# A change to a kernel

A Trainium2 kernel in raw Bass. Each change is traced through the code before it is run; then its result is given, and at the end why.

## The inputs

The reference program's inputs, by name, type and shape:

~~~text
x: float32 [512, 1024]
src: int32 [8192]
dst: int32 [8192]
L0_gnn_W_hh: float32 [2048, 1024]
L0_gnn_b_hh: float32 [1024]
L0_gnn_W_oo: float32 [2048, 1024]
L0_gnn_b_oo: float32 [1024]
L0_gnn_W_ho: float32 [2048, 1024]
L0_gnn_b_ho: float32 [1024]
L0_gnn_W_a: float32 [1024, 1]
L0_gnn_b_a: float32 [1]
L0_gnn_W_hn: float32 [2048, 1024]
L0_gnn_b_hn: float32 [1024]
L0_gnn_W_on: float32 [2048, 1024]
L0_gnn_b_on: float32 [1024]
L1_gnn_W: float32 [1024, 1024]
L1_gnn_b: float32 [1024]
~~~

## The kernel

This version passes the check below. Parts that the changes do not touch are left out, as marked.

~~~python
from contextlib import ExitStack
import concourse.bass as bass
from concourse import mybir
P = 128
FB = 512
KB = 1024
ALU = mybir.AluOpType
ACT = mybir.ActivationFunctionType
AX = mybir.AxisListType
F32 = mybir.dt.float32
F32R = mybir.dt.float32r
U16 = mybir.dt.uint16
# ... lines 13 to 19 left out
BIG = 1e30
def gnn_kernel(nc, x, src, dst, W_hh, b_hh, W_oo, b_oo, W_ho, b_ho, W_a, b_a,
               W_hn, b_hn, W_on, b_on, W1, b1, out):
    N, D = x.shape
    E = src.shape[0]
    NM = N // P
    KT = D // P
    NN = D // FB
    ET = E // P
    T_HH, T_OO = E_HH // P, E_OO // P
    T_HO = ET - T_HH - T_OO
    EARLY = T_HH + T_OO
    assert NM == 4 and KT == 8 and NN == 2 and N == FB and NH == P
    with ExitStack() as ctx:
        def sem(name):
            return ctx.enter_context(nc.semaphore(name))
# ... lines 36 to 38 left out
        def sb(name, shape, dt, size=None, over=None, shift=0):
            width = mybir.dt.size(dt)
            for n in shape[1:]:
                width *= n
            if over is None:
                off = at.get("end", BASE)
                at["end"] = off + -(-(size or width) // 32) * 32
            else:
                off = at[over] + shift
            at[name] = off
            return nc.alloc_sbuf_tensor_at(name, shape, dt, offset=off)
        actT_h = sb("actT_h", [P, KT, N], F32R)
        actT_l = sb("actT_l", [P, KT, N], F32R)
        hrow = sb("hrow", [P, NM, D], F32)
# ... lines 53 to 56 left out
        GB = 8
        gath = sb("gath", [P, GB, D], F32)
        logit_d = sb("logit_d", [P, 3, NM, N], F32)
        count_d = sb("count_d", [P, 3, NM, N], U16)
        OS = 4
        G, TC = 8, 7
        topsum = sb("topsum", [P, NM, D], F32)
        onehot = sb("onehot", [P, OS, 4, N], BF16, over="topsum")
        stage = sb("stage", [P, 4, FB], F32)
        bias2 = sb("bias2", [P, 2, D], F32)
# ... lines 67 to 72 stand in the diff
        span = sb("span", [ET, 2], F32)
        span_b = sb("span_b", [ET, 2], F32)
        base = sb("base", [ET, 1], F32)
        code = sb("code", [ET, 1], F32)
        GROUPS = {g: -(-ET // g) for g in (G, TC)}
        pow8 = sb("pow8", [1, G, G + 3], F32)
        code_row = sb("code_row", [1, ET + G], F32)
        code_w = sb("code_w", [1, ET + G], F32)
        pack_f = sb("pack_f", [1, G + 3], F32)
        pack_i = {g: sb(f"pack{g}_i", [1, GROUPS[g]], I32) for g in (G, TC)}
        node_f = sb("node_f", [P, ET, 3], F32)
        tabl_f = sb("tabl_f", [P, ET, 2], F32, over="logit_d", shift=20 * P)
# ... lines 85 to 91 stand in the diff
        ba = sb("ba", [P, 1], F32)
        stats = sb("stats", [P, NM, 2, 6], F32)
        mv = sb("mv", [P, NM, 2], F32)
        rstd = sb("rstd", [P, NM], F32)
        mx3 = sb("mx3", [P, 3, NM], F32)
# ... lines 97 to 99 left out
        den = sb("den", [P, NM], F32)
        rden = sb("rden", [P, NM], F32)
# ... lines 102 to 107 left out
        dinv = sb("dinv", [P, NM], F32)
        wrow = sb("wrow", [P, NM], F32)
        assert at["end"] <= nc.sbuf_usable_end
        hrow_h = sb("hrow_h", [P, NM, D], F32R, over="gath")
        hrow_l = sb("hrow_l", [P, NM, D], F32R, over="gath", shift=4 * NM * D)
# ... lines 113 to 119 stand in the diff
        ps = ctx.enter_context(nc.psum_tensor("ps", [P, 8, FB], F32))
        tab_a = nc.dram_tensor("tab_a", [3 * N, D], F32).ap()
        tab_b = nc.dram_tensor("tab_b", [3 * N, D], F32).ap()
        top_d = nc.dram_tensor("top_d", [N, D], F32).ap()
        s_x = [sem(f"x_loaded{m}") for m in range(NM)]
# ... lines 125 to 128 left out
        s_raw = [sem(f"raw_loaded{i}") for i in range(RAW)]
        s_high = sem("w_high_ready")
        s_low = sem("w_low_ready")
        s_slot = sem("w_slots_free")
        s_bank = sem("table_banks_done")
# ... lines 134 to 139 stand in the diff
        s_v = sem("vector_chain")
        s_rsin = sem("rsqrt_input")
        s_root = sem("square_roots")
        s_h = sem("h_rows")
        s_norm = sem("h_normed")
        s_tp = sem("transposed_banks")
# ... lines 146 to 150 left out
        s_ga = [sem(f"gathered_src{i}") for i in range(GB)]
        s_g = [sem(f"gathered{i}") for i in range(GB)]
        s_cdone = sem("counts_ready")
        s_ccopy = sem("counts_copied")
        s_edge = sem("gather_slots_free")
        s_stg = sem("index_staged")
        s_seen = sem("index_seen")
        s_oh = sem("onehots_ready")
        s_ohu = sem("onehot_slots_free")
        s_kind = sem("kind_counted")
# ... lines 161 to 166 stand in the diff
        s_hr_l = sem("rows_low")
        s_xr = [sem(f"residual_loaded{m}") for m in range(NM)]
        s_updbank = sem("last_update_banks")
        s_bsum = sem("update_summed")
# ... lines 171 to 175 left out
        s_outst = [sem(f"out_stored{i}") for i in range(2 * NM)]
        def passes(hi, lo, mh, ml):
            return ((hi, mh), (hi, ml), (lo, mh))
        block = ctx.enter_context(nc.Block())
# ... lines 180 to 188 stand in the diff
        TP_W1 = TP_Z + KT
        TP_G = TP_W1 + KT
        @block.sync
        def _(sp):
            for m in range(NM):
                sp.dma_start(gath[:, m, :], x[m * P:(m + 1) * P, :]).then_inc(s_x[m], 16)
# ... lines 195 to 197 left out
            for t, (w, _) in enumerate(KINDS):
                with sp.Fori(0, 2) as half:
                    for n in range(NN):
                        for k in range(KT):
                            load(w, half * D, n, (half * NN + n) + t * 2 * NN, k)
            q = CH_EDGE
            for w, row, n, _ in NODE[0] + NODE[1]:
# ... lines 205 to 207 left out
            for n in range(NN):
                sp.wait_ge(s_tp, TP_Z if n == 0 else TP_W1)
                sp.dma_start(w1row[:, :, :], W1[n * FB:(n + 1) * FB, :].rearrange("(o p) i -> p o i", p=P)).then_inc(s_w1row, 16)
            for n in range(NN):
# ... lines 212 to 218 left out
        def _(pool):
            nc.gpsimd.iota(iota_f[:, :], [[1, N]], base=0, channel_multiplier=0,
                           allow_small_or_imprecise_dtypes=True).then_inc(s_gconst, 1)
            nc.gpsimd.memset(zeros_r[:, :], 0.0).then_inc(s_gconst, 1)
            nc.gpsimd.memset(ident[:, :], 0.0).then_inc(s_pool, 1)
# ... lines 224 to 229 stand in the diff
                nc.gpsimd.memset(pow8[:, j, :], float(8 ** j)).then_inc(s_gconst, 1)
            nc.gpsimd.memset(code_row[:, :], 0.0).then_inc(s_gconst, 1)
            nc.gpsimd.memset(ones[:, :], 1.0).then_inc(s_gconst, 1)
            for m in range(NM):
# ... lines 234 to 236 left out
            def bias(place, b):
                pool.dma_start(bias2[:, place, :], b.rearrange("(a d) -> a d", a=1).partition_broadcast(P)).then_inc(s_bias, 16)
            bias(0, b_ho)
            bias(1, b_oo)
            pool.wait_ge(s_idxok, 1)
            def gather_src(q, s, kinds):
                pool.wait_ge(s_edge, q + 1)
                nc.gpsimd.tensor_copy(tabl_s[:, s, :], tabl_i[:, bass.ds(q, 1), :].rearrange("p a b -> p (a b)")).then_inc(s_stg, 1)
                pool.wait_ge(s_stg, q + 1)
                pool.sem_inc(s_seen, 1)
                pool.indirect_dma_start(out=gath[:, s, :], out_offset=None, in_=tab_a[0:kinds * N, :],
                                        in_offset=bass.IndirectOffsetOnAxis(ap=tabl_s[:, s, 0:1], axis=0)).then_inc(s_ga[s], 16)
            def gather_dst(s, u, kinds):
                pool.wait_ge(s_ga[s], u * 16 + 16)
                pool.sem_inc(s_seen, 1)
                pool.indirect_dma_start(out=gath[:, s, :], out_offset=None, in_=tab_b[0:kinds * N, :],
                                        in_offset=bass.IndirectOffsetOnAxis(ap=tabl_s[:, s, 1:2], axis=0),
                                        compute_op=ALU.add).then_inc(s_g[s], 16)
            def tables_landed(kinds):
                for i in range(4):
                    pool.wait_ge(s_st[i], 64 * kinds)
            def gather_run(first, end, kinds, pending=0):
                for q in range(first, end):
                    gather_src(q, q % GB, kinds)
                    if q - LAG >= first - pending:
                        gather_dst((q - LAG) % GB, (q - LAG) // GB, kinds)
            def gather_rest(end, kinds):
# ... lines 264 to 273 stand in the diff
                    gather_dst((s - LAG) % GB, i if s >= LAG else i - 1, 1)
            gather_run(T_HO // GB * GB, T_HO, 1, LAG)
            gather_rest(T_HO, 1)
            tables_landed(2)
            gather_run(T_HO, T_HO + T_OO, 2)
            gather_rest(T_HO + T_OO, 2)
            tables_landed(3)
            for q in range(T_HO + T_OO, ET):
# ... lines 282 to 293 stand in the diff
            for m in range(NM):
                pool.dma_start(hrow[:, m, :], x[m * P:(m + 1) * P, :]).then_inc(s_xr[m], 16)
            pool.wait_ge(s_top, NM)
            bias(0, b1)
# ... lines 298 to 304 left out
            else:
                chunk_done(eng, q)
        SUM_AT = {(6 + i, k): i * TC + k for i in range(6) for k in range(TC)}
        SUM_AT |= {(12, k): 42 + k for k in range(8)}
# ... lines 309 to 315 stand in the diff
            SLOT[q] = k % OS
            SLOT_FREE[q] = OS + user[k % OS] + 1
            user[k % OS] = ET + q
        LAST_OF_KIND = (T_HO - 1, T_HO + T_OO - 1, ET - 1)
        def is_a(q):
            return q // NN % 2 == 0
        @block.scalar
        def _(act):
            for j, e in enumerate((src, dst)):
                rows = e.rearrange("(t p) -> t p", p=P)
                to = 0
                for first, n in ((EARLY, T_HO), (T_HH, T_OO), (0, T_HH)):
# ... lines 328 to 336 left out
            def high(dst, b, count):
                act.wait_ge(s_tp, count)
                nc.scalar.copy(dst, ps[:, b, :]).then_inc(s_th, 1)
            for k in range(KT):
                high(actT_h[:, k, :], k, k + 1)
            def round_w(q, k):
                act.wait_ge(s_raw[k % RAW], (q * (KT // RAW) + k // RAW) * 16 + 16)
                act.wait_ge(s_slot, q * KT + k + 1)
                nc.scalar.copy(ring_h[:, k, :], raw[:, k % RAW, :]).then_inc(s_high, 1)
            def counts(t):
                act.wait_ge(s_cdone, t + 1)
                nc.scalar.copy(count_d[:, t, :, :], ps[:, 0:NM, :]).then_inc(s_ccopy, 1)
            def table(q, m):
                n, r = q % NN, q // 4 * N + m * P
                return (tab_a if is_a(q) else tab_b)[r:r + P, n * FB:(n + 1) * FB]
            def copy_a(q):
                for m in range(NM):
                    bank_done(act, q, m)
                    if q:
                        act.wait_ge(s_st[m], q * 16)
                    nc.scalar.copy(stage[:, m, :], ps[:, NM + m, :]).then_inc(s_copied, 1)
                    act.wait_ge(s_copied, NM + q * NM + m + 1)
                    act.dma_start(table(q, m), stage[:, m, :]).then_inc(s_st[m], 16)
            def store_b(q):
                for m in range(NM):
                    act.wait_ge(s_copied, NM + q * NM + m + 1)
                    act.dma_start(table(q, m), stage[:, m, :]).then_inc(s_st[m], 16)
            top_at = [0]
            def copy_top(c):
                chunk_done(act, CH_EDGE + c)
                for m in NODE[0][c][3]:
                    i = top_at[0]
                    top_at[0] += 1
                    n = NODE[0][c][2]
                    act.wait_ge(s_st[i % 4], 16 * (CH_EDGE + i // 4))
                    nc.scalar.copy(stage[:, i % 4, :], ps[:, NM + m, :]).then_inc(s_copied, 1)
                    act.wait_ge(s_copied, NM + CH_EDGE * NM + i + 1)
                    act.dma_start(top_d[m * P:(m + 1) * P, n * FB:(n + 1) * FB], stage[:, i % 4, :]).then_inc(s_st[i % 4], 16)
            def logit_parts(q):
                act.wait_ge(s_oh, ET + q + 1)
                s = SLOT[q]
                for i in (1, 2, 0):
                    ins = nc.scalar.mul(onehot[:, s, 1 + i, :], onehot[:, s, 1, :], lgs[:, i, q:q + 1])
                ins.then_inc(s_part, 1)
            def rounds(p, end):
                for i in range(p, end):
                    round_w(i // KT, i % KT)
# ... lines 384 to 390 stand in the diff
                        if q > CH_EDGE:
                            copy_top(q - 1 - CH_EDGE)
                        elif is_a(q - 1):
                            copy_a(q - 1)
                    if k == 4 and 0 < q <= CH_EDGE and not is_a(q - 1):
# ... lines 396 to 398 left out
                    if (q, k) == (3, 7):
                        counts(1)
                    if (q, k) == (4, 1):
                        counts(2)
# ... lines 403 to 411 stand in the diff
            act.wait_ge(s_mx, 1)
            for k in range(NM):
                for t in range(3):
# ... lines 415 to 428 stand in the diff
                act.wait_ge(s_slot, q * KT + k + 1)
                nc.scalar.copy(ring_h[:, k, :], ps[:, b, :]).then_inc(s_high, 1)
            for k in range(KT):
                high_w1(q, k, k, TP_Z + k + 1)
# ... lines 433 to 437 left out
                high(actT_h[:, k, :], k, TP_W1 + k + 1)
            for k in range(KT):
                high_w1(q + 1, k, NM + k % NM, TP_G + k + 1)
        @block.tensor
# ... lines 442 to 448 stand in the diff
            nc.tensor.transpose(ps[0:1, 6, 0:ET], code[:, :], ident[0:ET, 0:ET]).then_inc(s_idxT, 1)
            pe.wait_ge(s_spanok, 1)
            def codes(g, size):
                return nc.values_load_multi_w_load_instructions(
                    pack_i[size][0:1, bass.ds(g, 1)], engines=[mybir.EngineType.PE], min_val=0, max_val=8 ** size - 1,
                    skip_runtime_bounds_check_because="the codes are packed on the chip, 3 bits each")[1][0]
            def accumulate(code, t, s, parts):
                lo = code >> (3 * t)
                def block(j):
                    for i in range(parts):
                        mm = nc.tensor.matmul(ps[:, bass.ds((lo + j) & 3, 1), :].rearrange("p a n -> p (a n)"),
                                              onehot[:, s, 1 + i, j * P:(j + 1) * P], onehot[:, s, 0, :],
                                              start=False, stop=False, skip_group_check=True)
                    return mm
                with pe.If((lo & 4) > 0):
                    for j in range(1, NM):
                        block(j)
                block(0).then_inc(s_ohu, 1)
# ... lines 467 to 472 stand in the diff
                mm.then_inc(done, 1)
            pe.wait_ge(s_h, NM)
            for k in range(KT):
                for m in range(NM):
                    mm = nc.tensor.transpose(ps[:, k, m * P:(m + 1) * P], hrow[:, m, k * P:(k + 1) * P], ident[:, :])
                mm.then_inc(s_tp, 1)
            pe.wait_ge(s_tl, TP_H)
            def product(b, pairs):
                for i, (w, v) in enumerate(pairs):
                    mm = nc.tensor.matmul(ps[:, b, :], w, v, start=(i == 0), stop=(i == len(pairs) - 1))
                return mm
            def chunk(q, first, ms, bank_free=None, before=None, after=None, counted=False):
                for k in range(KT):
# ... lines 486 to 488 left out
                    for m in ms:
                        if k == 0 and bank_free:
                            bank_free(m)
                        for i, (w, v) in enumerate(passes(actT_h[:, k, m * P:(m + 1) * P], actT_l[:, k, m * P:(m + 1) * P],
                                                          ring_h[:, k, :], ring_l[:, k, :])):
                            mm = nc.tensor.matmul(ps[:, first + m, :], w, v, start=(k == 0 and i == 0),
                                                  stop=(k == KT - 1 and i == 2))
                        if counted and k == KT - 1 and m < NM - 1:
                            mm.then_inc(s_bank, 1)
                    mm.then_inc(s_slot, 1)
                    if after:
                        after(k)
            def edge_chunk(q, before=None, after=None):
                chunk(q, NM, range(NM), lambda m: pe.wait_ge(s_copied, q * NM + m + 1), before, after, counted=True)
            reg = [None]
            def count_tiles(g0, k):
                if k % 4 == 0:
                    reg[0] = codes(g0 + k // 4, G)
                for j in range(2):
                    t = 2 * k + j
                    pe.wait_ge(s_oh, g0 * G + t + 1)
                    accumulate(reg[0], t % G, t % OS, 1)
            def last_counts(k):
                for j in range(2):
                    t = 2 * k + j
                    q = ET - 2 * G + t
                    if q == T_HO or q == T_HO + T_OO:
                        kind = 1 if q == T_HO else 2
                        pe.wait_ge(s_ccopy, kind)
                        open_banks()
                    if t % G == 0:
                        reg[0] = codes(q // G, G)
                    pe.wait_ge(s_oh, q + 1)
                    accumulate(reg[0], t % G, t % OS, 1)
                    if q + 1 in (T_HO, T_HO + T_OO, ET):
# ... lines 524 to 529 left out
                    reg[0] = codes(i, TC)
                if k < TC:
                    add_logits(i * TC + k, k, k % OS)
            def last_sums(c, k):
                q = SUM_AT.get((c, k))
# ... lines 535 to 542 stand in the diff
                if q in LAST_OF_KIND:
                    close_banks(s_kind)
            open_banks()
            with pe.Fori(0, 3) as c:
                edge_chunk(c, after=lambda k: count_tiles(c * 2, k))
            edge_chunk(3, after=last_counts)
# ... lines 549 to 575 stand in the diff
                        for k in range(NM):
                            mm = nc.tensor.matmul(ps[:, 6, m:m + 1], adj[:, k, m * P:(m + 1) * P], ones[:, :], start=(k == 0), stop=(k == NM - 1))
                    mm.then_inc(s_deg, 1)
                if f == 5:
                    pe.wait_ge(s_dinv, 1)
                    for m in range(NM):
                        for k in range(NM):
                            mm = nc.tensor.matmul(ps[:, 7, m:m + 1], adj[:, k, m * P:(m + 1) * P], dinv[:, k:k + 1], start=(k == 0), stop=(k == NM - 1))
                    mm.then_inc(s_deg, 1)
# ... lines 585 to 587 left out
                product(f, [p for k in range(NM) for p in passes(hrow_h[:, k, c], hrow_l[:, k, c], attT_h[:, k, :], attT_l[:, k, :])]
                        ).then_inc(s_tp, 1)
            pe.wait_ge(s_tl, TP_Z)
            for c, (_, _, n, ms) in enumerate(NODE[1][:3]):
                chunk(q + c, n * NM, ms)
            q += 3
            for m in NODE[1][3][3]:
                for k in range(KT):
                    pe.wait_ge(s_low, RAW + q * KT + k + 1)
                    for i, (w, v) in enumerate(passes(actT_h[:, k, m * P:(m + 1) * P], actT_l[:, k, m * P:(m + 1) * P],
                                                      ring_h[:, k, :], ring_l[:, k, :])):
                        mm = nc.tensor.matmul(ps[:, NM + m, :], w, v, start=(k == 0 and i == 0), stop=(k == KT - 1 and i == 2))
                    if m == NM - 1:
                        mm.then_inc(s_slot, 1)
                    elif k == KT - 1:
                        mm.then_inc(s_updbank, 1)
            q += 1
            def w1_transposed(k, b):
                for o in range(4):
                    mm = nc.tensor.transpose(ps[:, b, o * P:(o + 1) * P], w1row[:, o, k * P:(k + 1) * P], ident[:, :])
                mm.then_inc(s_tp, 1)
# ... lines 609 to 614 left out
            for f in range(KT):
                c = slice(f * P, (f + 1) * P)
                pe.wait_ge(s_low, RAW + q * KT + f + 1)
                product(f, [p for k in range(NM) for p in passes(hrow_h[:, k, c], hrow_l[:, k, c], adj_h[:, k, :], adj_l[:, k, :])]
                        ).then_inc(s_tp, 1)
# ... lines 620 to 630 left out
        def _(dve):
            dve.sem_inc(s_low, RAW)
            dve.sem_inc(s_copied, NM)
            dve.sem_inc(s_edge, GB)
            chain = [0]
            def step(ins):
                chain[0] += 1
                ins.then_inc(s_v, 1)
                dve.wait_ge(s_v, chain[0])
            f32 = lambda ap: ap.bitcast(F32)
            def count_onehots(q, s):
                dve.wait_ge(s_ohu, q + 1)
                c = bass.ds(q, 1)
                nc.vector.tensor_scalar(onehot[:, s, 0, :], iota_f[:, :], node_f[:, c, 0], None, ALU.is_equal)
                nc.vector.tensor_scalar(onehot[:, s, 1, :], iota_f[:, :], node_f[:, c, 2], None, ALU.is_equal).then_inc(s_oh, 1)
            roots = [0]
            def rsqrt(out, val):
# ... lines 648 to 651 left out
                step(nc.vector.reciprocal(out, rs_root[:, :]))
                step(nc.vector.tensor_tensor(rs_t[:, :], out, out, ALU.mult))
                step(nc.vector.tensor_tensor(rs_t[:, :], rs_t[:, :], rs_in[:, :], ALU.mult))
                step(nc.vector.tensor_scalar(rs_t[:, :], rs_t[:, :], -0.5, 1.5, ALU.mult, ALU.add))
                return nc.vector.tensor_tensor(out, out, rs_t[:, :], ALU.mult)
            def row_stats(m, row):
                for i in range(2):
                    ins = nc.vector.bn_stats(stats[:, m, i, :], row[:, i * FB:(i + 1) * FB])
                step(ins)
                step(nc.vector.bn_aggr(mv[:, m, :], stats[:, m, :, :].rearrange("p a b -> p (a b)")))
            def row_scales():
                step(nc.vector.tensor_scalar(var_e[:, :], mv[:, :, 1], EPS, None, ALU.add))
                step(rsqrt(rstd[:, :], var_e[:, :]))
            def norm(m, src_row, dst_row):
                return nc.vector.tensor_scalar(dst_row, src_row, mv[:, m, 0:1], rstd[:, m:m + 1], ALU.subtract, ALU.mult)
            for m in range(NM):
                dve.wait_ge(s_x[m], 16)
                row_stats(m, gath[:, m, :])
            row_scales()
# ... lines 671 to 677 stand in the diff
            step(nc.vector.tensor_scalar(span_b[:, :], span[:, :], float(P), None, ALU.is_ge))
            for b in range(2, NM):
                step(nc.vector.scalar_tensor_tensor(out=span_b[:, :], in0=span[:, :], scalar=float(b * P),
                                                    in1=span_b[:, :], op0=ALU.is_ge, op1=ALU.add))
            step(nc.vector.tensor_scalar(base[:, :], span_b[:, 0:1], float(P), None, ALU.mult))
            step(nc.vector.tensor_tensor(code[:, :], span_b[:, 1:2], span_b[:, 0:1], ALU.is_gt))
            nc.vector.scalar_tensor_tensor(out=code[:, :], in0=code[:, :], scalar=4.0, in1=span_b[:, 0:1], op0=ALU.mult, op1=ALU.add)
            nc.vector.tensor_scalar(rows_f[:, 2, :], rows_f[:, 1, :], base[:, 0:1], None, ALU.subtract).then_inc(s_idxT, 1)
            dve.wait_ge(s_idxT, 2)
            step(nc.vector.tensor_copy(code_row[:, 0:ET], ps[0:1, 6, 0:ET]))
            for g, n in GROUPS.items():
                step(nc.vector.tensor_tensor(code_w[:, 0:g * n].rearrange("p (n t) -> p n t", t=g),
                                             code_row[:, 0:g * n].rearrange("p (n t) -> p n t", t=g),
                                             pow8[:, 0:g, 0:n].rearrange("p t n -> p n t"), ALU.mult))
                step(nc.vector.tensor_reduce(pack_f[:, 0:n], code_w[:, 0:g * n].rearrange("p (n t) -> p n t", t=g), AX.X, ALU.add))
                step(nc.vector.tensor_copy(pack_i[g][:, :], pack_f[:, 0:n]))
            nc.vector.tensor_copy(node_f[:, :, :].rearrange("p t j -> p j t"),
                                  ps[:, 7, 0:3 * ET].rearrange("p (j t) -> p j t", j=3)).then_inc(s_spanok, 1)
            dve.wait_ge(s_spanok, 1)
            for a, b, t in ((0, T_HO, 0), (T_HO, T_HO + T_OO, 1), (T_HO + T_OO, ET, 2)):
                step(nc.vector.tensor_scalar(tabl_f[:, a:b, :], node_f[:, a:b, 0:2], float(t * N), None, ALU.add))
            nc.vector.tensor_copy(tabl_i[:, :, :], tabl_f[:, :, :]).then_inc(s_idxok, 1)
            def low(dst, high, b, count):
                dve.wait_ge(s_th, count)
                nc.vector.tensor_tensor(dst, ps[:, b, :], f32(high), ALU.subtract).then_inc(s_tl, 1)
            for k in range(KT):
                low(actT_l[:, k, :], actT_h[:, k, :], k, k + 1)
            def low_w(q, k):
                dve.wait_ge(s_high, q * KT + k + 1)
                nc.vector.tensor_tensor(ring_l[:, k, :], raw[:, k % RAW, :], f32(ring_h[:, k, :]), ALU.subtract).then_inc(s_low, 1)
            def copy_b(q):
                dve.wait_ge(s_bias, 32 if q < 8 else 48)
                for m in range(NM):
                    bank_done(dve, q, m)
                    dve.wait_ge(s_st[m], q * 16)
                    nc.vector.tensor_tensor(stage[:, m, :], ps[:, NM + m, :], bias2[:, q // 4 % 2, q % NN * FB:(q % NN + 1) * FB],
                                            ALU.add).then_inc(s_copied, 1)
            def edge(q):
                s = q % GB
                dve.wait_ge(s_g[s], q // GB * 16 + 16)
                nc.vector.scalar_tensor_tensor(out=gath[:, s, :], in0=gath[:, s, :], scalar=0.0, in1=wa_b[:, :],
                                               op0=ALU.max, op1=ALU.mult, accum_out=lg[:, q:q + 1]).then_inc(s_edge, 1)
            def split_logits(a, b):
                dve.wait_ge(s_edge, GB + b)
                step(nc.vector.tensor_scalar(lgr[:, a:b], lg[:, a:b], ba[:, 0:1], None, ALU.add))
                for i in range(3):
                    step(nc.vector.tensor_copy(lgp[:, i, a:b], lgr[:, a:b]))
                    if i < 2:
                        step(nc.vector.tensor_tensor(lgr[:, a:b], lgr[:, a:b], lgp[:, i, a:b], ALU.subtract))
                step(nc.vector.tensor_copy(lgs[:, :, a:b], lgp[:, :, a:b]))
            def logit_onehots(q):
                dve.wait_ge(s_ohu, SLOT_FREE[q])
                for j, e in ((0, 0), (1, 2)):
                    ins = nc.vector.tensor_scalar(onehot[:, SLOT[q], j, :], iota_f[:, :], node_f[:, q, e:e + 1], None, ALU.is_equal)
                ins.then_inc(s_oh, 1)
            def inverse_counts(t, k):
# ... lines 734 to 750 stand in the diff
                    for j in range(2):
                        count_onehots(c * 2 * G + 2 * k + j, (2 * k + j) % OS)
            for k in range(KT):
                low_w(3, k)
                for j in range(2):
                    count_onehots(ET - 2 * G + 2 * k + j, (2 * k + j) % OS)
# ... lines 757 to 763 stand in the diff
                sums = [SUM_AT[q, k] for k in range(KT) if (q, k) in SUM_AT]
# ... lines 765 to 787 stand in the diff
            q = CH_EDGE + 4
            for i in range(4):
                dve.wait_ge(s_st[i], 16 * (CH_EDGE + 2))
            def rows_low(m):
                dve.wait_ge(s_hr_h, m + 1)
                nc.vector.tensor_tensor(hrow_l[:, m, :], hrow[:, m, :], f32(hrow_h[:, m, :]), ALU.subtract).then_inc(s_hr_l, 1)
            rows_low(0)
            rows_low(1)
            for k in range(NM):
                for t in range(3):
                    dve.wait_ge(s_exp, 3 * k + t + 1)
                    ins = nc.vector.tensor_tensor_reduce(out=logit_d[:, t, k, :], in0=logit_d[:, t, k, :], in1=count_d[:, t, k, :],
                                                         scale=1.0, scalar=0.0, op0=ALU.mult, op1=ALU.add,
                                                         accum_out=den3[:, k, t:t + 1])
                step(ins)
# ... lines 803 to 811 stand in the diff
                low(attT_l[:, k, :], attT_h[:, k, :], k, TP_H + k + 1)
            step(nc.vector.tensor_tensor(adj[:, :, :], count_d[:, 0, :, :], count_d[:, 1, :, :], ALU.add))
            step(nc.vector.tensor_tensor(adj[:, :, :], adj[:, :, :], count_d[:, 2, :, :], ALU.add))
            for k in range(NM):
                ins = nc.vector.scalar_tensor_tensor(out=adj[:, k, :], in0=iota_f[:, :], scalar=rowid[:, k:k + 1],
                                                     in1=adj[:, k, :], op0=ALU.is_equal, op1=ALU.add)
            ins.then_inc(s_adj, 1)
            for k in range(KT):
                if k == 2:
                    dve.wait_ge(s_deg, 1)
                    rsqrt(dinv[:, :], ps[:, 6, 0:NM]).then_inc(s_dinv, 1)
                if k == 5:
# ... lines 824 to 829 stand in the diff
                dve.wait_ge(s_topl[m], 16)
                dve.wait_ge(s_bias, 16 * 5)
                nc.vector.tensor_tensor(topsum[:, m, :], topsum[:, m, :], bias2[:, 0 if m == 0 else 1, :], ALU.add).then_inc(s_top, 1)
            dve.wait_ge(s_top, NM)
            def update(c):
                _, _, n, ms = NODE[1][c]
                h = slice(n * FB, (n + 1) * FB)
                for j, m in enumerate(ms):
# ... lines 838 to 841 left out
                    nc.vector.tensor_tensor(topsum[:, m, h], topsum[:, m, h], ps[:, n * NM + m, :], ALU.add).then_inc(s_bsum, 1)
                    bsums[0] += 1
                    dve.wait_ge(s_bsum, bsums[0])
                    dve.wait_ge(s_xr[m], 16)
                    step(nc.vector.scalar_tensor_tensor(out=hrow[:, m, h], in0=topsum[:, m, h], scalar=0.0, in1=hrow[:, m, h],
                                                        op0=ALU.max, op1=ALU.add))
                    nc.vector.bn_stats(stats[:, m, n, :], hrow[:, m, h])
# ... lines 849 to 855 stand in the diff
            update(3)
            def low_w1(q, k, b):
                dve.wait_ge(s_high, q * KT + k + 1)
                nc.vector.tensor_tensor(ring_l[:, k, :], ps[:, b, :], f32(ring_h[:, k, :]), ALU.subtract).then_inc(s_low, 1)
            q += 4
            for m in range(NM):
                step(nc.vector.bn_aggr(mv[:, m, :], stats[:, m, :, :].rearrange("p a b -> p (a b)")))
            row_scales()
            step(nc.vector.tensor_tensor(rstd[:, :], rstd[:, :], dinv[:, :], ALU.mult))
# ... lines 865 to 877 left out
            def outputs(n):
                c = slice(n * FB, (n + 1) * FB)
                chunk_done(dve, q + n)
                for m in range(NM):
                    step(nc.vector.scalar_tensor_tensor(out=topsum[:, m, c], in0=bias2[:, 0, c], scalar=wrow[:, m:m + 1],
                                                        in1=ps[:, m, :], op0=ALU.mult, op1=ALU.add))
                    nc.vector.scalar_tensor_tensor(out=topsum[:, m, c], in0=topsum[:, m, c], scalar=dinv[:, m:m + 1],
                                                   in1=hrow[:, m, c], op0=ALU.mult, op1=ALU.add).then_inc(s_out, 1)
# ... lines 886 to 906 left out
~~~

## The check

Each version is built for the chip and then run in the instruction-level simulator with its race detector on. The run must end, and the outputs must be finite and agree with the reference within bounds. A version can fail by a data race, a semaphore race, a deadlock, NaN or inf, wrong values, a read of memory that it has not written, or a refusal by the build. The simulator fills memory that was never written with NaN and refuses most reads of bytes that still belong to an earlier tile.

## Change 1, to the kernel above

~~~diff
--- before.py
+++ after.py
@@ -67,6 +67,7 @@
         wa_b = sb("wa_b", [P, D], F32)
         iota_f = sb("iota_f", [P, N], FP16)
         ident = sb("ident", [P, P], F32)
+        ident_b = sb("ident_b", [P, P], BF16)
         zeros_r = sb("zeros_r", [P, N], BF16)
         rows_i = sb("rows_i", [ET, 2, P], I32, over="logit_d")
         rows_f = sb("rows_f", [ET, 3, P], F32, over="logit_d", shift=8 * P)
@@ -85,7 +86,6 @@
         tabl_i = sb("tabl_i", [P, ET, 2], U32)
         tabl_s = sb("tabl_s", [P, GB, 2], U32)
         lg = sb("lg", [P, ET], F32)
-        lgb = sb("lgb", [P, ET], F32)
         lgr = sb("lgr", [P, ET], F32)
         lgp = sb("lgp", [P, 3, ET], BF16)
         lgs = sb("lgs", [P, 3, ET], F32)
@@ -113,7 +113,9 @@
         w1row = sb("w1row", [P, 4, D], F32, over="logit_d", shift=4 * NM * N)
         attT_h = sb("attT_h", [P, NM, N], F32R, over="logit_d", shift=4 * NM * N)
         attT_l = sb("attT_l", [P, NM, N], F32R, over="logit_d", shift=8 * NM * N)
-        mask = sb("mask", [P, NM, N], F32, over="gath", shift=4 * NM * D)
+        mask_b = [sb("mask_ho", [P, NM, N], BF16, over="logit_d", shift=4 * (2 * NM * N + 2 * N)),
+                  sb("mask_oo", [P, NM, N], BF16, over="bias2", shift=4 * D),
+                  sb("mask_hh", [P, NM, N], BF16, over="bias2")]
         adj = sb("adj", [P, NM, N], F32, over="stage")
         adj_h = sb("adj_h", [P, NM, N], F32R, over="logit_d")
         adj_l = sb("adj_l", [P, NM, N], F32R, over="count_d")
@@ -134,6 +136,7 @@
         s_copied = sem("table_banks_free")
         s_st = [sem(f"stage_stored{i}") for i in range(4)]
         s_topl = [sem(f"top_loaded{m}") for m in range(NM)]
+        s_mask = sem("masks_ready")
         s_part = sem("onehot_parts_ready")
         s_pool = sem("pool_chain")
         s_gconst = sem("consts_made")
@@ -161,6 +164,7 @@
         s_kfree = sem("kind_banks_free")
         s_mx = sem("row_max_ready")
         s_exp = sem("exp_done")
+        s_rden = sem("row_sums_ready")
         s_att = sem("attention_ready")
         s_top = sem("top_banks_free")
         s_hr_h = sem("rows_high")
@@ -180,9 +184,9 @@
         KINDS = ((W_ho, b_ho), (W_oo, b_oo), (W_hh, b_hh))
         TILES = (T_HO, T_OO, T_HH)
         CH_EDGE = 3 * 2 * NN
-        NODE = [[(w, r, n, ms) for w, ms in halves for n in range(NN)]
-                for r, halves in ((0, ((W_on, (1, 2, 3)), (W_hn, (0,)))), (D, ((W_hn, (0,)), (W_on, (1, 2, 3)))))]
-        TOP = [(m, n) for _, _, n, ms in NODE[0] for m in ms]
+        hn, on = (W_hn, (0,)), (W_on, (1, 2, 3))
+        NODE = [[(w, r, n, ms) for (w, ms), n in order]
+                for r, order in ((0, ((on, 0), (hn, 0), (hn, 1), (on, 1))), (D, ((hn, 0), (hn, 1), (on, 0), (on, 1))))]
         TP_H = KT
         TP_ATT = TP_H + NM
         TP_Z = TP_ATT + KT
@@ -224,6 +228,8 @@
             pool.wait_ge(s_pool, 1)
             nc.gpsimd.affine_select(out=ident[:, :], in_=ident[:, :], compare_op=ALU.not_equal, fill=1.0,
                                     base=0, pattern=[[-1, P]], channel_multiplier=1).then_inc(s_gconst, 1)
+            pool.wait_ge(s_gconst, 3)
+            nc.gpsimd.tensor_copy(ident_b[:, :], ident[:, :]).then_inc(s_gconst, 1)
             nc.gpsimd.iota(rowid[:, :], [[P, NM]], base=0, channel_multiplier=1,
                            allow_small_or_imprecise_dtypes=True).then_inc(s_gconst, 1)
             for j in range(G):
@@ -264,10 +270,15 @@
                 for q in range(end - LAG, end):
                     gather_dst(q % GB, q // GB, kinds)
             LAG = 3
+            for i in range(4):
+                pool.wait_ge(s_st[i], 32)
+            for q in range(GB):
+                gather_src(q, q, 1)
             tables_landed(1)
             pool.wait_ge(s_copied, NM + NM * 4)
+            for q in range(GB - LAG):
+                gather_dst(q, 0, 1)
             bias(0, b_hh)
-            gather_run(0, GB, 1)
             with pool.Fori(1, T_HO // GB) as i:
                 for s in range(GB):
                     gather_src(i * GB + s, s, 1)
@@ -282,12 +293,11 @@
                 gather_src(q, q % GB, 3)
             for q in range(T_HO + T_OO, ET):
                 gather_dst(q % GB, q // GB, 3)
-            pool.wait_ge(s_copied, NM + NM * CH_EDGE)
-            bias(0, b_hn)
-            bias(1, b_on)
             pool.wait_ge(s_ohu, OS + 2 * ET)
             for i in range(4):
                 pool.wait_ge(s_st[i], 16 * (CH_EDGE + 2))
+            bias(0, b_hn)
+            bias(1, b_on)
             for m in range(NM):
                 pool.dma_start(topsum[:, m, :], top_d[m * P:(m + 1) * P, :]).then_inc(s_topl[m], 16)
             pool.wait_ge(s_hr_l, NM)
@@ -309,7 +319,7 @@
         SUM_AT |= {(13, k): 50 + k for k in range(2)}
         SUM_AT |= {(13, 4 + k): 52 + k for k in range(4)}
         SUM_AT |= {(14, k): 56 + k for k in range(6)}
-        SUM_AT |= {(15, 4 + k): 62 + k for k in range(2)}
+        SUM_AT |= {(15, k): 62 + k for k in range(2)}
         assert sorted(SUM_AT.values()) == list(range(ET))
         SLOT, SLOT_FREE, user = {}, {}, {s: ET - OS + s for s in range(OS)}
         for (_, k), q in sorted(SUM_AT.items()):
@@ -384,7 +394,8 @@
             AHEAD = 2
             def edge_chunk(q):
                 for k in range(KT):
-                    rounds(q * KT + k + AHEAD, q * KT + k + AHEAD + 1)
+                    if q * KT + k + AHEAD < (CH_EDGE + 4) * KT:
+                        rounds(q * KT + k + AHEAD, q * KT + k + AHEAD + 1)
                     if (q, k) in SUM_AT:
                         logit_parts(SUM_AT[q, k])
                     if k == 2 and q:
@@ -403,9 +414,7 @@
             rounds(0, AHEAD)
             for q in range(CH_EDGE + 4):
                 edge_chunk(q)
-            copy_top(3)
             q = CH_EDGE + 4
-            rounds(q * KT + AHEAD, (q + 1) * KT)
             act.wait_ge(s_edge, ET + GB)
             for m in range(NM):
                 nc.scalar.copy(hrow_h[:, m, :], hrow[:, m, :]).then_inc(s_hr_h, 1)
@@ -415,14 +424,20 @@
                     nc.scalar.activation(logit_d[:, t, k, :], logit_d[:, t, k, :], ACT.Exp,
                                          bias=nmx[:, k:k + 1]).then_inc(s_exp, 1)
             for k in range(NM):
+                act.wait_ge(s_rden, k + 1)
+                nc.scalar.mul(logit_d[:, 0, k, :], logit_d[:, 0, k, :], rden[:, k:k + 1]).then_inc(s_att, 1)
+            copy_top(3)
+            for k in range(NM):
                 high(attT_h[:, k, :], k, TP_H + k + 1)
             for k in range(KT):
                 if k == 2:
                     root(1)
+                if k < 4:
+                    round_w(q, k)
                 high(actT_h[:, k, :], k, TP_ATT + k + 1)
             act.wait_ge(s_adj, 1)
             nc.scalar.copy(adj_h[:, :, :], adj[:, :, :]).then_inc(s_adjs, 1)
-            rounds((q + 1) * KT, (q + 4) * KT)
+            rounds(q * KT + 4, (q + 4) * KT)
             q += 4
             def high_w1(q, k, b, count):
                 act.wait_ge(s_tp, count)
@@ -442,7 +457,7 @@
         def _(pe):
             pe.sem_inc(s_slot, KT)
             pe.sem_inc(s_ohu, OS)
-            pe.wait_ge(s_gconst, 6 + G)
+            pe.wait_ge(s_gconst, 7 + G)
             pe.wait_ge(s_idxT, 1)
             for j in range(3):
                 nc.tensor.transpose(ps[:, 7, j * ET:(j + 1) * ET], rows_f[:, j, :], ident[0:ET, 0:ET])
@@ -467,6 +482,10 @@
             def open_banks():
                 for b in range(NM):
                     nc.tensor.matmul(ps[:, b, :], zeros_r[:, 0:P], zeros_r[:, :], start=True, stop=False, skip_group_check=True)
+            def open_masked(t):
+                pe.wait_ge(s_mask, t + 1)
+                for b in range(NM):
+                    nc.tensor.matmul(ps[:, b, :], ident_b[:, :], mask_b[t][:, b, :], start=True, stop=False, skip_group_check=True)
             def close_banks(done):
                 for b in range(NM):
                     mm = nc.tensor.matmul(ps[:, b, :], zeros_r[:, 0:P], zeros_r[:, :], start=False, stop=True, skip_group_check=True)
@@ -535,8 +554,9 @@
                 if q is None:
                     return
                 if q in (T_HO, T_HO + T_OO):
-                    pe.wait_ge(s_kfree, 1 if q == T_HO else 2)
-                    open_banks()
+                    t = 1 if q == T_HO else 2
+                    pe.wait_ge(s_kfree, NM * t)
+                    open_masked(t)
                 if q % TC == 0 or (c, k) == (12, 0) or q in (T_HO, T_HO + T_OO):
                     reg[0] = codes(q // TC, TC)
                 add_logits(q, q % TC, SLOT[q])
@@ -549,27 +569,30 @@
             edge_chunk(4)
             edge_chunk(5)
             pe.wait_ge(s_ccopy, 3)
-            open_banks()
+            open_masked(0)
             with pe.Fori(0, 6) as i:
                 edge_chunk(i + 6, before=lambda k: uniform_sums(i, k))
             q = CH_EDGE
             base = NM + NM * CH_EDGE
-            waits = (NM * CH_EDGE + 1, base, None, base + 7)
+            waits = (NM * CH_EDGE + 1, None, base + 4, None)
             for c, (_, _, _, ms) in enumerate(NODE[0]):
                 free = None
                 if waits[c]:
-                    free = lambda m: pe.wait_ge(s_copied, waits[c] + (m if c < 2 else 0))
+                    free = lambda m: pe.wait_ge(s_copied, waits[c] + (m if c == 0 else 0))
                 chunk(q + c, NM, ms, free, before=lambda k: last_sums(q + c, k))
-            pe.wait_ge(s_kfree, 3)
+            pe.wait_ge(s_kfree, 3 * NM)
             q += 4
-            pe.wait_ge(s_att, NM)
-            for k in range(NM):
-                for m in range(NM):
+            for m in range(NM):
+                pe.wait_ge(s_att, m + 1)
+                for k in range(NM):
                     mm = nc.tensor.transpose(ps[:, k, m * P:(m + 1) * P], logit_d[:, 0, m, k * P:(k + 1) * P], ident[:, :])
-                mm.then_inc(s_tp, 1)
+                    if m == NM - 1:
+                        mm.then_inc(s_tp, 1)
             pe.wait_ge(s_tl, TP_ATT)
             pe.wait_ge(s_hr_l, NM)
             for f in range(KT):
+                if f == 1:
+                    pe.wait_ge(s_copied, base + 8)
                 if f == 2:
                     pe.wait_ge(s_adj, 1)
                     for m in range(NM):
@@ -671,7 +694,7 @@
             for m in range(NM):
                 norm(m, gath[:, m, :], hrow[:, m, :]).then_inc(s_norm, 1)
             dve.wait_ge(s_idx, 96)
-            dve.wait_ge(s_gconst, 6 + G)
+            dve.wait_ge(s_gconst, 7 + G)
             step(nc.vector.tensor_copy(rows_f[:, 0:2, :], rows_i[:, :, :]))
             nc.vector.tensor_reduce(span[:, 0:1], rows_f[:, 1, :], AX.X, ALU.min)
             step(nc.vector.tensor_reduce(span[:, 1:2], rows_f[:, 1, :], AX.X, ALU.max))
@@ -734,17 +757,15 @@
                 dve.wait_ge(s_ccopy, t + 1)
                 step(nc.vector.tensor_scalar(logit_d[:, t, k, :], count_d[:, t, k, :], 1.0, None, ALU.max))
                 nc.vector.reciprocal(logit_d[:, t, k, :], logit_d[:, t, k, :])
+            def make_mask(t):
+                dve.wait_ge(s_ccopy, t + 1)
+                nc.vector.tensor_scalar(mask_b[t][:, :, :], count_d[:, t, :, :], 0.0, -BIG, ALU.is_equal, ALU.mult).then_inc(s_mask, 1)
             def copy_kind(t):
                 dve.wait_ge(s_kind, t + 1)
-                nc.vector.tensor_tensor(logit_d[:, t, :, :], ps[:, 0:NM, :], logit_d[:, t, :, :], ALU.mult).then_inc(s_kfree, 1)
-            def mask_kind(t):
-                dve.wait_ge(s_kfree, t + 1)
-                step(nc.vector.tensor_scalar(mask[:, :, :], count_d[:, t, :, :], 0.0, -BIG, ALU.is_equal, ALU.mult))
                 for k in range(NM):
-                    ins = nc.vector.tensor_tensor_reduce(out=logit_d[:, t, k, :], in0=logit_d[:, t, k, :], in1=mask[:, k, :],
-                                                         scale=1.0, scalar=-BIG, op0=ALU.add, op1=ALU.max,
-                                                         accum_out=mx3[:, t, k:k + 1])
-                step(ins)
+                    nc.vector.tensor_tensor_reduce(out=logit_d[:, t, k, :], in0=ps[:, k, :], in1=logit_d[:, t, k, :],
+                                                   scale=1.0, scalar=-BIG, op0=ALU.mult, op1=ALU.max,
+                                                   accum_out=mx3[:, t, k:k + 1]).then_inc(s_kfree, 1)
             with dve.Fori(0, 3) as c:
                 for k in range(KT):
                     low_w(c, k)
@@ -757,7 +778,7 @@
                 if k == 0:
                     copy_b(2)
             dve.wait_ge(s_const, 32)
-            INVERSE_AT = dict(zip([(4, 3), (4, 5), (4, 7), (5, 5), (5, 7)] + [(c, 7) for c in range(6, 12)] + [(13, 7)],
+            INVERSE_AT = dict(zip([(4, 3), (4, 5), (4, 7), (5, 3), (5, 5), (5, 7)] + [(c, 7) for c in range(6, 12)],
                                   [(t, k) for t in range(3) for k in range(NM)]))
             low_w(4, 0)
             for q in range(4, CH_EDGE + 4):
@@ -765,23 +786,21 @@
                 if sums:
                     split_logits(sums[0], sums[-1] + 1)
                 for k in range(KT):
-                    low_w((q * KT + k + 1) // KT, (k + 1) % KT)
+                    if (q, k) != (CH_EDGE + 3, KT - 1):
+                        low_w((q * KT + k + 1) // KT, (k + 1) % KT)
                     if (q, k) in SUM_AT:
                         logit_onehots(SUM_AT[q, k])
                     if k == 2 and q <= CH_EDGE and not is_a(q - 1):
                         copy_b(q - 1)
                     if (q, k) in INVERSE_AT:
                         inverse_counts(*INVERSE_AT[q, k])
-                    if (q, k) in ((13, 3), (14, 7), (15, 7)):
+                    if (q, k) in ((5, 1), (9, 5), (12, 5)):
+                        make_mask((q - 5) // 3)
+                    if (q, k) in ((13, 3), (14, 7), (15, 3)):
                         copy_kind(q - 13)
                     if (q + 1, k) in SUM_AT:
                         edge(SUM_AT[q + 1, k])
-                    if (q, k) == (15, 3):
-                        mask_kind(0)
-            mask_kind(1)
-            mask_kind(2)
-            for k in range(1, KT):
-                low_w(CH_EDGE + 4, k)
+            dve.wait_ge(s_kfree, 3 * NM)
             step(nc.vector.tensor_tensor(mx[:, :], mx3[:, 0, :], mx3[:, 1, :], ALU.max))
             step(nc.vector.tensor_tensor(mx[:, :], mx[:, :], mx3[:, 2, :], ALU.max))
             nc.vector.tensor_scalar(nmx[:, :], mx[:, :], -1.0, None, ALU.mult).then_inc(s_mx, 1)
@@ -803,9 +822,8 @@
                 nc.vector.tensor_tensor(logit_d[:, 0, k, :], logit_d[:, 0, k, :], logit_d[:, 1, k, :], ALU.add)
                 step(nc.vector.tensor_reduce(den[:, k:k + 1], den3[:, k, :], AX.X, ALU.add))
                 step(nc.vector.tensor_scalar(den[:, k:k + 1], den[:, k:k + 1], 1e-30, None, ALU.max))
-                nc.vector.tensor_tensor(logit_d[:, 0, k, :], logit_d[:, 0, k, :], logit_d[:, 2, k, :], ALU.add)
-                step(nc.vector.reciprocal(rden[:, k:k + 1], den[:, k:k + 1]))
-                nc.vector.tensor_scalar(logit_d[:, 0, k, :], logit_d[:, 0, k, :], rden[:, k:k + 1], None, ALU.mult).then_inc(s_att, 1)
+                nc.vector.reciprocal(rden[:, k:k + 1], den[:, k:k + 1])
+                nc.vector.tensor_tensor(logit_d[:, 0, k, :], logit_d[:, 0, k, :], logit_d[:, 2, k, :], ALU.add).then_inc(s_rden, 1)
             rows_low(2)
             rows_low(3)
             for k in range(NM):
@@ -824,6 +842,8 @@
                     dve.wait_ge(s_deg, 2)
                     nc.vector.tensor_copy(wrow[:, :], ps[:, 7, 0:NM]).then_inc(s_dinv, 1)
                 low(actT_l[:, k, :], actT_h[:, k, :], k, TP_ATT + k + 1)
+                if k < 4:
+                    low_w(q, k)
             dve.wait_ge(s_adjs, 1)
             nc.vector.tensor_tensor(adj_l[:, :, :], adj[:, :, :], f32(adj_h[:, :, :]), ALU.subtract).then_inc(s_adjs, 1)
             for m in range(NM):
@@ -849,7 +869,7 @@
             bsums = [0]
             for c in range(4):
                 for k in range(KT):
-                    if c:
+                    if c or k >= 4:
                         low_w(q + c, k)
                     if k == 4 and c:
                         update(c - 1)
~~~

### Trace

1. The hunks in order.
- `ident_b` is added: [P,P] BF16, 256 bytes. `lgb` is removed: ET*4 = 256 bytes with ET = 64.
- `mask` over `gath` becomes `mask_b`: `mask_ho` over `logit_d`, `mask_oo` over `bias2` at 4*D, `mask_hh` over `bias2`.
- Semaphores `s_mask` and `s_rden` are added.
- The `NODE` order changes, and `TOP` is removed.
- Pool copies `ident` to `ident_b`; the first gathers move ahead of `tables_landed(1)`; the `bias(0, b_hn)` and `bias(1, b_on)` loads move later.
- `SUM_AT` row 15 uses k = 0, 1.
- Scalar: `rounds` is capped, `copy_top(3)` is delayed, attention is scaled on Scalar.
- Tensor: `open_masked`, new `waits`, per-row `s_att`, and a wait at f == 1.
- Vector: `make_mask`, a fused `copy_kind`, new `INVERSE_AT`, low parts moved.

2. Space. `ident_b` adds 128*2 = 256 bytes and `lgb` frees 64*4 = 256. ET is 64, because `sorted(SUM_AT.values()) == list(range(ET))` ends at 63. The sum is unchanged.

3. Constants. The `s_gconst` increments that print are iota, `zeros_r`, the `affine_select`, the new copy, `rowid`, G of `pow8`, `code_row` and `ones`: 7 + G. Both waits become 7 + G. The new `pool.wait_ge(s_gconst, 3)` meets exactly the first three increments, so `ident` is complete before the copy. The copy is SBUF to SBUF on GpSimd, F32 to BF16, which is legal.

4. Mask placement. `logit_d` is 3*4*512*4 = 24576 bytes. `mask_ho` starts at 4*(4096+1024) = 20480 and holds 4*512*2 = 4096 bytes, so it ends at 24576. That is `logit_d[:, 2, 2:4, :]`, since t = 2 starts at 16384 and each k takes 2048. `make_mask(0)` runs at (5,1). `inverse_counts(2, 2)` writes the same bytes later. Which slots? The `INVERSE_AT` list has six entries, (4,3) (4,5) (4,7) (5,3) (5,5) (5,7), then c = 6..11 at k = 7: twelve in all. Entry 10, (t=2, k=2), falls at (10,7), and entry 11 at (11,7). `open_masked(0)` reads `mask_ho` on Tensor after chunk 5 and before chunk 6. Does Vector at (10,7) follow it? At q = 10, `low_w` waits `s_high`, which waits `s_slot` of chunk 9, incremented by matmuls later in Tensor order than `open_masked(0)`. Matmuls complete in program order, as the Trainium skill's TensorE page says. Closed by `act.wait_ge(s_slot, q * KT + k + 1)`.

5. Other uses of that region. `tabl_f` is at shift 20*128 = 2560, `rows_f` at 1024 for 1536 bytes; both are low in `logit_d` and earlier on Vector. `w1row` spans 8192 to 24576, written by DMA after Z, late. No conflict with `mask_ho` here.

6. Masks over `bias2`. `bias2` is [P,2,1024] F32: place 0 at 0–4095, place 1 at 4096–8191. `mask_oo` fills place 1, `mask_hh` fills place 0. Place 1 held `b_oo`, read by `copy_b(q)` with q // 4 % 2 == 1, that is q = 6 and 7 (b chunks have q//2 odd). `copy_b(7)` runs at (8,2). `make_mask(1)` is at (9,5), later on the same engine, with many instructions and waits between. Place 0 holds `b_hh` for q = 10, 11; `copy_b(11)` runs at (12,2), and `make_mask(2)` at (12,5).

7. Is the write after `copy_b(11)` ordered by more than queue order? Both are on Vector, which is strict FIFO, and `low_w` at k = 3, 4 carries waits between. The `s_copied` increments of `copy_b(11)` are also awaited by others. Tensor's chunk 12 waits for them at k = 0, and before `make_mask(2)` Vector's `logit_onehots` at (12,5) waits for the `s_ohu` increment of Tensor's later sum at (12,1), so here waits order the write after the read.

8. Readers of the masks against the reload of `bias2`. `bias(0, b_hn)` now follows `pool.wait_ge(s_ohu, OS + 2 * ET)`. `s_ohu` counts each tile: OS + ET counts + ET logits, so the last sum at chunk 15, k = 1 is complete, and `open_masked(2)` precedes it in Tensor order. Closed by that wait. The first use of `b_hn` and `b_on` is after `s_bias` 16*5; the five loads are `b_ho`, `b_oo`, `b_hh`, `b_hn`, `b_on`. `b_hh` into place 0 waits `NM + NM * 4`: `copy_b(3)` done.

9. Does `s_bias` 48 in `copy_b(q >= 8)` now arrive in time? `bias(0, b_hh)` precedes the Fori, which needs `s_edge`. `copy_b(10)` comes at (11,2). Before it Pool needs only table stores of kind 0. No cycle there.

10. The early gathers. Before: `tables_landed(1)` waits 64 per slot. Each slot has 16 per chunk q, so after chunk 1 (a chunks q = 0, 1) a slot stands at 32. The added wait is 32, and `gather_src` reads `tab_a[0:N]`, written by q = 0, 1. `gather_src(q, ...)` for q = 0..7 needs `s_edge >= q+1`, preset to GB. `gath` held x rows at load, read by Vector's `row_stats` and `norm` at the start; stores of chunk 0 come far later through `hrow` and `s_h`. Can `s_st` reach 32 through a mixture? `copy_a(1)` waits `s_st[m] >= 16` before its store, so 32 means both. Closed. `gather_dst` then runs q = 0..4; with `LAG` 3 the old run(0,8) also ended at dst 4. The Fori continues with s = 0 calling dst(5). The count matches. `s_seen` increments stay in number.

11. The sums in PSUM. `open_masked(t)` writes ident_b.T @ mask into banks 0–3: mask[p, b, n] is 0 or -1e30, BF16. The sums are then multiplied by the inverse count, `max(count,1)` inverted, so masked entries have inverse 1 and remain -1e30. The products ident*mask with zeros stay finite. Counted entries start from 0. The old code added the mask after the division, giving the same value. `accumulate` and `add_logits` use `start=False`, so they add. For masked entries no edge adds a logit, since count 0 means no edge.

12. Operand order in `make_mask`: `is_equal` 0.0 then mult -BIG, U16 in, BF16 out. -1e30 is in BF16 range. Row max over kinds: `nmx` = -max. If a row has no edges at all, exp gives exp(0) = 1, then multiplied by count 0. Finite. With -1e30 minus a finite max, exp gives 0.

13. The fused `copy_kind` reads one tensor from PSUM and one from SBUF: legal. Row k increments `s_kfree` once, NM per kind, and Tensor waits NM*t before `open_masked(t)`. `copy_kind(0)` at (13,3) waits `s_kind` 1; kind 0 closes at T_HO - 1. Tensor sums at (13,0..1) are 50, 51 and (13,4) is 52. The pause suggests T_HO = 52 and, from (14,5) = 61 and (15,0) = 62, T_OO = 10. Before Tensor's (13,4) wait, Vector must reach (13,3). Its `low_w` at (13,2) produces step 4; Tensor's (13,1) needs less. At (13,3), Vector first does `low_w` for k = 4, needing `s_high` from Scalar, needing only the previous chunk's slot. No cycle.

14. Kind 2: `copy_kind(1)` at (14,7), kind 1 closing at (14,5). Tensor (15,0) then waits `NM*2`. Vector at (14,7) issues `low_w(15,0)` first. `copy_kind(2)` at (15,3) waits kind 3, closing at (15,1). Vector steps (15,0..1) issue `logit_onehots` 62, 63. `split_logits(62..63)` at q = 15 start needs `edge` 62, 63 at (14,0), (14,1), because `(q + 1, k) in SUM_AT`. Pool's gathers for these slots are ahead. No cycle. Slot reuse: k%4 = 0, 1 follows users 60 and 61 or 56.., taken from the sorted loop, so `SLOT_FREE` adapts; the sort key order matches q order.

15. `INVERSE_AT` before `copy_kind`: all twelve end at (11,7). (4,3) needs `s_ccopy` 1, (5,3) is entry 3 (t=0), (6,7) t=1 at `s_ccopy` 2, from Scalar (3,7): available. `make_mask(0)` at (5,1) needs 1; Tensor's wait on `s_mask` 1 after chunk 5 is met.

16. `NODE[0]` is now on0 (1,2,3), hn0 (0), hn1 (0), on1 (1,2,3). Bases: `base` = NM + 48 = 52. Chunk 12 banks 5,6,7 need `copy_b(11)` counts 49+m. Chunk 13 bank 4: free needs `copy_b(11)` m = 0, i.e. 49; chunk 12 already waited 50 at least through m = 1. Chunk 14 bank 4 needs chunk 13's `copy_top`: copies 3 + 1 = base+4. Chunk 15 banks 5–7 need chunk 12's copies, base+3, already awaited. Then f = 4..7 of the products write banks 4–7, and f == 1 waits base + 8, all eight copies (3+1+1+3). Could Scalar block? `copy_top(3)` sits after `s_rden`, before `high(attT_h)`.

17. That order: Tensor transposes need `s_att`, given before `copy_top(3)`; `copy_top(3)` needs chunk 15 complete and `s_st`. i = 5,6,7 wait `16*(CH_EDGE+1)`. Fine. But `copy_top` reuses `stage`, while `adj` lies over `stage` on Vector; Vector waits `s_st[i]` for 16*(CH_EDGE+2) before `rows_low(0)`. 18. Does that Vector wait come before `s_rden`? Per slot `s_st[i]` gets 16 for each of 12 table chunks, then 16 for each of copies i and i + 4, so 16*14 = 224 needs copies 4 to 7. Copies 0–2, 3 and 4 come in `copy_top(0..2)`, called at q = 13, 14, 15. Copies 5, 6, 7 come only in `copy_top(3)`. Vector's unchanged `dve.wait_ge(s_st[i], 16 * (CH_EDGE + 2))` therefore stops at i = 1, at 208. It stands before `rows_low(0)`, the den3 reductions and the `.then_inc(s_rden, 1)`. Scalar stands at `act.wait_ge(s_rden, k + 1)` with k = 0, before `copy_top(3)`. Each waits on the other. Before the change, `copy_top(3)` preceded `s_mx` and the exps, so nothing closed the cycle.

19. Could something else free it? The printed increments of `s_st` are only in `copy_a`, `store_b` and `copy_top`, all on Scalar. Pool also waits for 224 before loading `topsum`, and Tensor waits for `s_att`. Nothing else supplies them.

20. Weighing: masks, gathers and sum banks close by the waits quoted. The cycle between `s_st` on Vector and `s_rden` on Scalar holds on every schedule and is met before any output is stored. The forecast is a hang after chunk 15, once the exps have been issued.

Verdict before the run: it deadlocks (chance of passing: 4 in 100).

### Result

The version deadlocked.

~~~text
DeadlockException: Deadlock detected!
simulate(): machine quiescent with 41 timeline(s) still parked — deadlock:
  core 0 I-1280: parked on SemWait { wait: SyncWait { sync_type: semaphore, id: 122, ant_name: Some("stage_stored1"), wait_mode: sem_ge_imm, wait_value: Some(224), wait_reg: None }, receive_overhead_ns: 8 }
  core 0 I-2180: parked on SemWait { wait: SyncWait { sync_type: semaphore, id: 171, ant_name: Some("row_sums_ready"), wait_mode: sem_ge_imm, wait_value: Some(1), wait_reg: None }, receive_overhead_ns: 8 }
  core 0 I-6765: parked on SemWait { wait: SyncWait { sync_type: semaphore, id: 172, ant_name: Some("attention_ready"), wait_mode: sem_ge_imm, wait_value: Some(1), wait_reg: None }, receive_overhead_ns: 29 }
[cut]
~~~

## Trying a fix

Step 18 found it: `stage_stored1` parked at 224 is Vector's early wait, `row_sums_ready` at 1 is Scalar's `s_rden` wait, `attention_ready` at 1 is Tensor's. The stage drain must guard `adj`, its first Vector overwriter, without preceding `s_rden`. The message is cut.

~~~diff
--- before.py
+++ after.py
@@ -806,6 +806,4 @@
             nc.vector.tensor_scalar(nmx[:, :], mx[:, :], -1.0, None, ALU.mult).then_inc(s_mx, 1)
             q = CH_EDGE + 4
-            for i in range(4):
-                dve.wait_ge(s_st[i], 16 * (CH_EDGE + 2))
             def rows_low(m):
                 dve.wait_ge(s_hr_h, m + 1)
@@ -829,4 +827,6 @@
             for k in range(NM):
                 low(attT_l[:, k, :], attT_h[:, k, :], k, TP_H + k + 1)
+            for i in range(4):
+                dve.wait_ge(s_st[i], 16 * (CH_EDGE + 2))
             step(nc.vector.tensor_tensor(adj[:, :, :], count_d[:, 0, :, :], count_d[:, 1, :, :], ALU.add))
             step(nc.vector.tensor_tensor(adj[:, :, :], adj[:, :, :], count_d[:, 2, :, :], ALU.add))
~~~

Vector can now give all `s_rden` increments, so Scalar reaches `copy_top(3)` and supplies the last stores before `adj` overwrites `stage`. The earlier `rows_low` and `attT_l` writes lie over `gath` and `logit_d`, not `stage`. No count or space changes. The remaining risk is a race or wrong value in the tail, which the hang kept from running; the printed waits there appear to close. Chance of passing: 85 in 100.

The patched version passed the check.

The run confirms that moving the wait lets the program end within bounds; the patched version was not run on a chip. The patch cures the fault and gives up nothing of the change. "is Vector's early wait" is doubtful: I-1280 is likely Pool's identical wait, as it lies below Scalar's and Tensor's numbers and Vector's block comes last. Vector's own line would then be in the cut part; the patch leaves Pool's wait where it was, so the pass shows that Vector's wait closed the cycle. "its first Vector overwriter" is false: `copy_b` writes `stage` earlier; `adj` is the first after the last stores.

## Why change 1 failed

A wait must not precede, on its engine, what its own increments depend on; the rule comes from the code. In the passing kernel the same Vector wait was harmless, because `copy_top(3)` stood directly after the chunk loop, ahead of the exps, and needed nothing that Vector gave after that wait. A chip would hang too, since the waits are ordinary semaphore waits; not run.

The trace in hindsight. The forecast was right, by the right cause: step 18 decided it with 208 against 224.

Step 8's closing by `s_ohu` rests in part on `add_logits`, whose body is not printed. Steps 11 and 12 pass over rounding: -1e30 is not a BF16 value, so "giving the same value" is not exact, and "exp(0) = 1" for a row without edges depends on whether the row max takes the rounded mask or the F32 `scalar=-BIG`. The count of 0 makes both harmless.

Step 13's "The pause suggests T_HO = 52" and T_OO = 10 are guesses from the table, since E_HH and E_OO are not printed. Its "produces step 4" is loose: `low_w` at (13,2) makes the low part for k = 3, and k = 4 comes at (13,3). Its "needing only the previous chunk's slot" leaves out the `s_raw` wait in `round_w`. Step 16 rested on `chunk` without its lines 486 to 488 and on `chunk_done`, whose body is not printed.

The pass of the patched version supports the closings on masks, gathers and sum banks in the simulator, all together; no run tested those hunks one by one.

To carry over. When a change delays an engine's increments behind a new wait, recount every wait elsewhere that needs one of them, and check that the increment which the new wait needs does not depend on such a wait.
